# A change to a kernel

A Trainium2 kernel in Tile for eight cores. Each change is traced through the code before it is run; then its result is given, and at the end why.

## The inputs

From the reference program:

~~~python
kernel_name = 'mk_xattn_seq_d1_seqx_r2_03d48e'
~~~

The reference program's inputs, by name, type and shape, before any split over the cores:

~~~text
x: bfloat16 [4, 1024, 1024]
ctx_2048: bfloat16 [4, 1601, 1024]
mask_Bx1xSxS2_ff0: bfloat16 [4, 1, 1024, 1601]
L0_xattn_Wq: bfloat16 [1024, 1024]
L0_xattn_bq: bfloat16 [1024]
L0_xattn_Wk: bfloat16 [1024, 256]
L0_xattn_bk: bfloat16 [256]
L0_xattn_Wv: bfloat16 [1024, 256]
L0_xattn_bv: bfloat16 [256]
L0_xattn_Wo: bfloat16 [1024, 1024]
L0_xattn_bo: bfloat16 [1024]
L0_xattn_gamma: bfloat16 [1024]
L0_xattn_beta: bfloat16 [1024]
~~~

## The kernel

This version passes the check below.

~~~python
from contextlib import ExitStack
from concourse import bass, mybir
from concourse.libnrt import PhysicalAddress, logical_to_physical_core_id
from concourse.kernels.custom_comms.mesh import tile_mesh_allgather_device
from concourse.masks import make_identity
from concourse.replica_groups import get_dma_mask_from_physical
F32 = mybir.dt.float32
BF16 = mybir.dt.bfloat16
AF = mybir.ActivationFunctionType
ALU = mybir.AluOpType
P = 128
S = 1601
NS = 13
H = 1024
LB = 4
EPS = 1e-6
NARMS = 128
PB = 22
PB2 = 17
SCALE = 32 ** -0.5
RZ_LO, RZ_HI = 1e-30, 1e20
MASK_OFF, MASK_LO, MASK_HI = -300.0, -60.0, 20.0
def input_shard_spec():
    return {
        "x": (("core_a", "core_b"), "hbm", None),
        "ctx_2048": (("core_a", "core_b"), None, None),
        "mask_Bx1xSxS2_ff0": (("core_a", "core_b"), None, "hbm", None),
    }
def rows(s):
    return min(P, S - s * P)
def kernel(tc, ins, outs):
    nc = tc.nc
    x = ins["x"][0]
    ctx = ins["ctx_2048"][0]
    mask = ins["mask_Bx1xSxS2_ff0"][0, 0]
    wq, wk, wv, wo = (ins["L0_xattn_W" + c] for c in "qkvo")
    bq, bk, bv, bo = (ins["L0_xattn_b" + c] for c in "qkvo")
    gamma, beta = ins["L0_xattn_gamma"], ins["L0_xattn_beta"]
    out = outs[0]
    outer = ExitStack()
    es = ExitStack()
    with outer:
        const = outer.enter_context(tc.sbuf_pool(name="const", bufs=1))
        late = outer.enter_context(ExitStack())
        ec = es.enter_context
        outer.push(es)
        two = ec(tc.sbuf_pool(name="two", bufs=2))
        four = ec(tc.sbuf_pool(name="four", bufs=4))
        pp = ec(tc.sbuf_pool(name="pp", bufs=PB))
        ps_s = ec(tc.psum_pool(name="ps_s", bufs=3))
        ps_m = ec(tc.psum_pool(name="ps_m", bufs=1))
        x_sb = const.tile([P, LB, H], BF16, name="x_sb")
        wqp = const.tile([P, 2, 8, 4, P], BF16, name="wqp")
        wk_sb = const.tile([P, 8, 256], BF16, name="wk_sb")
        wv_sb = const.tile([P, 8, 256], BF16, name="wv_sb")
        brow = const.tile([10, P], BF16, name="brow")
        bvb = const.tile([P, 256], BF16, name="bvb")
        ctxT = const.tile([P, 8, NS * P], BF16, name="ctxT")
        KT = const.tile([P, 2, NS * P], BF16, name="KT")
        V = const.tile([P, NS, 8, 34], BF16, name="V")
        biasc = const.tile([P, 10], F32, name="biasc")
        mhalf = const.tile([P, 1], F32, name="mhalf")
        epst = const.tile([P, 1], F32, name="epst")
        rzall = const.tile([P, LB, 32], F32, name="rzall")
        mok = const.tile([P, 2, LB, 2], F32, name="mok")
        mcnt = const.tile([P, 3, LB, 2], F32, name="mcnt")
        ones = const.tile([P, 1], BF16, name="ones")
        warm = const.tile([P, 512], BF16, name="warm")
        flags = const.tile([1, 8, 16], F32, name="flags")
        ident = const.tile([P, P], BF16, name="ident")
        blocks = [(0, P), (P, P), (2 * P, P), (3 * P, 64), (3 * P + 64, 64)]
        NB = len(blocks)
        recv = [nc.dram_tensor(f"recv{i}", [8, n, H], BF16) for i, (_, n) in enumerate(blocks)]
        cc = ec(tc.collective(replica_groups=[list(range(8))], shared_outs=[r[:] for r in recv] + [flags[:]], sems=NB + 7))
        ec(tc.manual_schedule())
        early = ExitStack()
        outer.push(early)
        pp2 = early.enter_context(tc.sbuf_pool(name="pp2", bufs=PB2, side="right"))
        ps2 = ExitStack()
        outer.push(ps2)
        ps_x = [ps2.enter_context(tc.psum_pool(name="ps_x", bufs=1))]
        x_r = x.rearrange("(b p) h -> p b h", p=P)
        wq_r = wq[:, :].rearrange("(k p) n -> p k n", p=P)
        wk_r = wk[:, :].rearrange("(k p) n -> p k n", p=P)
        wv_r = wv[:, :].rearrange("(k p) n -> p k n", p=P)
        wo_r = wo[:, :].rearrange("(k p) n -> p k n", p=P)
        ld = nc.sync.dma_start
        ctx_nat = {}
        mask_nat = {}
        wq_st = {}
        def load_ctx(s):
            t = pp2.tile([P, H], BF16, name="q")
            ctx_nat[s] = t
            n = rows(s)
            ld(out=t[:n, :], in_=ctx[s * P : s * P + n, :])
        def load_mask(lb):
            t = two.tile([P, S], BF16, name="maskn")
            mask_nat[lb] = t
            ld(out=t[:], in_=mask[lb * P : (lb + 1) * P, :])
        def load_x(lb):
            ld(out=x_sb[:, lb, :], in_=x_r[:, lb, :])
        def load_wq(c, i):
            t = pp2.tile([P, H], BF16, name="q")
            wq_st[c, i] = t
            ld(out=t[:].rearrange("p (k n) -> p k n", k=2), in_=wq_r[:, 2 * i : 2 * i + 2, c * 512 : c * 512 + 512])
        def perm_wq(c, k, op):
            op(wqp[:, c, k].rearrange("p g (j d) -> p g j d", j=4), wq_st[c, k // 2][:, (k % 2) * 512 : (k % 2) * 512 + 512].rearrange("p (j g d) -> p g j d", j=4, g=4))
        ld(out=brow[0:4, :].rearrange("g (j d) -> g j d", j=4), in_=bq[0:512].rearrange("(j g d) -> g j d", j=4, g=4))
        ld(out=brow[4:8, :].rearrange("g (j d) -> g j d", j=4), in_=bq[512:1024].rearrange("(j g d) -> g j d", j=4, g=4))
        ld(out=brow[8:10, :], in_=bk[:].rearrange("(c n) -> c n", c=2))
        load_ctx(0)
        ld(out=wk_sb[:], in_=wk_r)
        load_x(0)
        for i in range(4):
            load_wq(0, i)
        load_ctx(1)
        load_mask(0)
        load_ctx(2)
        load_ctx(3)
        load_ctx(4)
        ld(out=bvb[:], in_=bv[None, :].to_broadcast([P, 256]))
        ld(out=wv_sb[:], in_=wv_r)
        for s in range(5, 9):
            load_ctx(s)
        load_x(1)
        for i in range(4):
            load_wq(1, i)
        nc.vector.memset(warm[:], 0.0)
        make_identity(nc, ident[:])
        nc.vector.memset(V[:, :, :, 32:33], 1.0)
        nc.vector.memset(mhalf[:], -0.5)
        nc.vector.memset(ones[:], 1.0)
        nc.vector.memset(epst[:], EPS)
        xT = {}
        QT = {}
        emT = {}
        onat = {}
        flip = [0]
        now = [-1]
        def misc(shape, dt):
            flip[0] ^= 1
            pool = ps_x[0] if ps_x and flip[0] else ps_m
            return pool.tile(shape, dt, name="m")
        def chunks(n, cost, fn):
            return [(cost, lambda i=i: fn(i)) for i in range(n)]
        def warmup(n):
            t = ps_s.tile([P, 2, 512], F32, name="s")
            for i in range(n):
                nc.tensor.matmul(t[:, i % 2, :], warm[:, 0:P], warm[:], start=True, stop=True)
        def bias_item():
            t = misc([P, 10], BF16)
            nc.tensor.transpose(t[:], brow[:], ident[:10, :10])
            nc.vector.tensor_copy(biasc[:], t[:])
        def xt_item(lb, op=nc.vector.tensor_copy):
            def f(i):
                t = misc([P, 8, P], BF16)
                for k in range(8):
                    nc.tensor.transpose(t[:, k, :], x_sb[:, lb, k * P : (k + 1) * P], ident[:])
                xT[lb] = four.tile([P, 8, P], BF16, name="xT")
                op(xT[lb][:], t[:])
            return chunks(1, 1024, f)
        def ct_item(s, op=nc.vector.tensor_copy):
            def f(i):
                n = rows(s)
                t = misc([P, 8, P], BF16)
                src = ctx_nat.pop(s)
                for k in range(8):
                    nc.tensor.transpose(t[:, k, :n], src[:n, k * P : (k + 1) * P], ident[:n, :n])
                op(ctxT[:, :, s * P : s * P + n], t[:, :, :n])
            return chunks(1, 1024, f)
        def q_item(lb, c):
            st = {}
            def f(i):
                if i == 0:
                    st["t"] = misc([P, 4, P], F32)
                t = st["t"]
                for k in (2 * i, 2 * i + 1):
                    for g in range(4):
                        nc.tensor.matmul(t[:, g, :], wqp[:, c, k, g, :], xT[lb][:, k, :], start=(g == 0 and k == 0), stop=(g == 3 and k == 7))
                if i == 3:
                    q = two.tile([P, 4, P], BF16, name="QT", bufs=3)
                    QT[lb, c] = q
                    nc.vector.tensor_tensor(q[:], t[:], biasc[:, 4 * c : 4 * c + 4, None].to_broadcast([P, 4, P]), ALU.add)
            return chunks(4, 1024, f)
        def qg_item(lb, c, g):
            def f(i):
                t = misc([P, P], F32)
                for k in range(8):
                    nc.tensor.matmul(t[:], wqp[:, c, k, g, :], xT[lb][:, k, :], start=k == 0, stop=k == 7)
                if g == 0:
                    QT[lb, c] = two.tile([P, 4, P], BF16, name="QT", bufs=3)
                nc.vector.tensor_scalar(QT[lb, c][:, g, :], t[:], biasc[:, 4 * c + g : 4 * c + g + 1], None, ALU.add)
            return chunks(1, 1024, f)
        def k_item(ss, c):
            st = {}
            def f(i):
                if i == 0:
                    st["t"] = misc([P, 4, P], F32)
                t = st["t"]
                s = ss[i]
                n = rows(s)
                for k in range(8):
                    nc.tensor.matmul(t[:, i, :n], wk_sb[:, k, c * P : (c + 1) * P], ctxT[:, k, s * P : s * P + n], start=(i == 0 and k == 0), stop=(i == len(ss) - 1 and k == 7))
                if i == len(ss) - 1:
                    w = sum(rows(a) for a in ss)
                    nc.vector.tensor_scalar(KT[:, c, ss[0] * P : ss[0] * P + w], t[:].rearrange("p a b -> p (a b)")[:, 0:w], biasc[:, 8 + c : 9 + c], None, ALU.add)
            return chunks(len(ss), 1024, f)
        v_done = {}
        def v_item(ss, c):
            st = {}
            def f(i):
                if i == 0:
                    st["t"] = misc([P, 4, P], F32)
                t = st["t"]
                s = ss[i]
                n = rows(s)
                for k in range(8):
                    nc.tensor.matmul(t[:n, i, :], ctxT[:, k, s * P : s * P + n], wv_sb[:, k, c * P : (c + 1) * P], start=(i == 0 and k == 0), stop=(i == len(ss) - 1 and k == 7))
                if i == len(ss) - 1:
                    m = len(ss)
                    nc.vector.tensor_tensor(
                        V[:n, ss[0] : ss[0] + m, 4 * c : 4 * c + 4, 0:32],
                        t[:n, 0:m, :].rearrange("p a (h d) -> p a h d", h=4),
                        bvb[:n, None, c * P : (c + 1) * P].to_broadcast([n, m, P]).rearrange("p a (h d) -> p a h d", h=4),
                        ALU.add,
                    )
                    v_done.update({(x, c): now[0] for x in ss})
            return chunks(len(ss), 1024, f)
        def m_item(lb, half):
            def f(i):
                if half == 0:
                    emT[lb] = four.tile([P, NS, P], BF16, name="emT")
                ss = list(range(0, 8)) if half == 0 else list(range(8, NS))
                t = misc([P, 8, P], BF16)
                for i, s in enumerate(ss):
                    n = rows(s)
                    nc.tensor.transpose(t[:n, i, :], mask_nat[lb][:, s * P : s * P + n], ident[:])
                if half == 0:
                    nc.scalar.activation(emT[lb][:, 0:8, :], t[:], AF.Exp)
                else:
                    nc.scalar.activation(emT[lb][:, 8:12, :], t[:, 0:4, :], AF.Exp)
                    nc.scalar.activation(emT[lb][:65, 12, :], t[:65, 4, :], AF.Exp)
            return chunks(1, 1024 if half == 0 else 640, f)
        def mask_range(lb, i):
            hf, kind = divmod(i, 3)
            m = mask_nat[lb][:, hf * 801 : min(S, hf * 801 + 801)]
            d = two.tile([P, 801], BF16, name="mscr", bufs=1)[:, 0 : min(801, S - hf * 801)]
            acc = mcnt[:, kind, lb, hf : hf + 1]
            if kind == 0:
                nc.vector.tensor_scalar(d, m, MASK_LO, 0.0, ALU.is_lt, ALU.add, accum_out=acc)
            elif kind == 1:
                nc.vector.tensor_scalar(d, m, MASK_OFF, 0.0, ALU.is_le, ALU.add, accum_out=acc)
            else:
                nc.vector.tensor_scalar(d, m, MASK_HI, 0.0, ALU.is_gt, ALU.add, accum_out=acc)
        def mask_ok():
            nc.vector.tensor_tensor(mok[:, 0], mcnt[:, 0], mcnt[:, 1], ALU.is_equal)
            nc.vector.tensor_scalar(mok[:, 1], mcnt[:, 2], 0.0, None, ALU.is_equal)
        phases = [(0, 0, 0, P), (1, 0, 0, P), (2, 0, 0, P), (3, 0, 0, P), (0, 1, 0, P), (1, 1, 0, P), (2, 1, 0, P), (3, 1, 0, 64), (3, 1, 64, 64)]
        steps = []
        for ph, (lb, c, l0, nl) in enumerate(phases):
            w = P // nl
            for s0 in range(0, NS, w):
                steps.append((ph, tuple(range(s0, min(NS, s0 + w)))))
        NT = len(steps)
        first = [min(t for t in range(NT) if steps[t][0] == ph) for ph in range(len(phases))]
        s_ps = {}
        p_sb = {}
        def scores(t):
            ph, ss = steps[t]
            lb, c, l0, nl = phases[ph]
            tl = [ps_s.tile([P, 2, 512], F32, name="s") for _ in range(2)]
            for i, s in enumerate(ss):
                n = rows(s)
                for j in range(4):
                    r = slice(32 * j, 32 * j + 32)
                    q = QT[lb, c][r, :, l0 : l0 + nl]
                    o = tl[j // 2][:n, j % 2, i * 4 * nl : (i + 1) * 4 * nl]
                    if nl == P:
                        q = q.rearrange("p g l -> p (g l)")
                    else:
                        o = o.rearrange("p (g l) -> p g l", g=4)
                    nc.tensor.matmul(o, KT[r, c, s * P : s * P + n], q, start=i == 0, stop=i == len(ss) - 1)
            s_ps[t] = tl
        def expo(t, h):
            ph, ss = steps[t]
            nl = phases[ph][3]
            n = rows(ss[0])
            w = len(ss) * 4 * nl
            pool = pp2 if (t < NS and h == 1) else pp
            p = pool.tile([P, 2, 512], BF16, name="q" if pool is pp2 else "p")
            p_sb[t, h] = p
            if w == 512:
                nc.scalar.activation(p[:n].rearrange("p a l -> p (a l)"), s_ps[t][h][:n].rearrange("p a l -> p (a l)"), AF.Exp, scale=SCALE)
            else:
                nc.scalar.activation(p[:n, :, 0:w], s_ps[t][h][:n, :, 0:w], AF.Exp, scale=SCALE)
        def on_pool(t, h):
            return h == 1 and t < NT - 8 and (t < 13 or t % 2 == 1)
        def mult(t, h):
            ph, ss = steps[t]
            lb, c, l0, nl = phases[ph]
            p = p_sb[t, h]
            eng = nc.gpsimd if on_pool(t, h) else nc.vector
            n = rows(ss[0])
            if nl == P:
                v = p[:n].rearrange("p a (g l) -> p (a g) l", l=P)
                eng.tensor_tensor(v, v, emT[lb][:n, ss[0], None, :].to_broadcast([n, 8, P]), ALU.mult)
            else:
                for i, s in enumerate(ss):
                    v = p[:n, :, i * 256 : i * 256 + 256].rearrange("p a (g l) -> p a g l", g=4)
                    eng.tensor_tensor(v, v, emT[lb][:n, s, None, None, l0 : l0 + nl].to_broadcast([n, 2, 4, nl]), ALU.mult)
        av_ps = {}
        av_done = {}
        def av_chunk(ph, h, t):
            lb, c, l0, nl = phases[ph]
            ss = steps[t][1]
            half = nl < P
            slot = (ph, 0) if half else (ph, h)
            opening = t == first[ph] and (h == 0 or not half)
            closing = ss[-1] == NS - 1 and (h == 1 or not half)
            if opening:
                av_ps[slot] = av_pool[0].tile([P, 8, 33], F32, name="m")
            a = av_ps[slot]
            p = p_sb.pop((t, h))
            pf = p[:].rearrange("p a l -> p (a l)")
            for si, s in enumerate(ss):
                n = rows(s)
                for i in range(4 if half else 8):
                    jj = i // 2 if half else i // 4
                    o = jj * 512 + si * 256 + (i % 2) * P if half else i * P
                    to = 4 * h + i if half else i
                    nc.tensor.matmul(
                        a[:, to, :],
                        pf[:n, o : o + P],
                        V[:n, s, 4 * c + 2 * h + jj, 0:33],
                        start=opening and si == 0 and i == 0,
                        stop=closing and si == len(ss) - 1 and i == (3 if half else 7),
                    )
            if closing:
                if half:
                    o = onat[lb, l0] = L["two"].tile([P, 8, 32], BF16, name="onh")[:]
                    rz = rzall[:, lb, 16 + l0 // 8 : 24 + l0 // 8, None]
                else:
                    if lb not in onat:
                        onat[lb] = four.tile([P, 32, 32], BF16, name="onat")
                    h0 = 16 * c + 8 * h
                    o = onat[lb][:, h0 : h0 + 8, :]
                    rz = rzall[:, lb, h0 : h0 + 8, None]
                nc.vector.reciprocal(rz, a[:, :, 32:33])
                nc.vector.tensor_tensor(o, a[:, :, 0:32], rz.to_broadcast([P, 8, 32]), ALU.mult)
                av_done[ph, 1 if half else h] = now[0]
        oT = {}
        yt = {}
        stt = {}
        L = {}
        def open_late():
            early.close()
            L["one"] = lp = late.enter_context(tc.sbuf_pool(name="late", bufs=1, side="right"))
            L["two"] = late.enter_context(tc.sbuf_pool(name="late2", bufs=2, side="right"))
            for nm, shape in (("wo", [P, 8, H]), ("bo", [P, H]), ("ga", [P, H]), ("be", [P, H])):
                L[nm] = lp.tile(shape, BF16, name="l_" + nm)
            ld(out=L["wo"][:], in_=wo_r)
            L["wop"] = lp.tile([P, 2, 2, H], BF16, name="l_wop")
            wo_p = wo[:, :].rearrange("(h jj gp g2 d) n -> h jj gp d g2 n", h=4, jj=2, gp=2, g2=2)
            for h in range(2):
                for jj in range(2):
                    for gp in range(2):
                        p0 = jj * 64 + gp * 32
                        ld(out=L["wop"][p0 : p0 + 32, h], in_=wo_p[2 + h, jj, gp])
            for nm, src in (("bo", bo), ("ga", gamma), ("be", beta)):
                ld(out=L[nm][:], in_=src[None, :].to_broadcast([P, H]))
        def ot_item(lb, k0, k1):
            def f(i):
                if lb not in oT:
                    oT[lb] = L["two"].tile([P, 8, P], BF16, name="oT")
                t = misc([P, 8, P], BF16)
                o = onat[lb][:].rearrange("p h d -> p (h d)")
                for k in range(k0, k1):
                    nc.tensor.transpose(t[:, k - k0, :], o[:, k * P : (k + 1) * P], ident[:])
                nc.vector.tensor_copy(oT[lb][:, k0:k1, :], t[:, 0 : k1 - k0, :])
            return chunks(1, 128 * (k1 - k0), f)
        def oth(key, t, op):
            oT[key] = L["two"].tile([P, 2, P], BF16, name="oTh")
            o = onat[key].rearrange("p h d -> p (h d)")
            for h in range(2):
                nc.tensor.transpose(t[:, h, :], o[:, h * P : (h + 1) * P], ident[:])
            op(oT[key][:], t[:, 0:2, :])
        def oth_item(key):
            return chunks(1, 256, lambda i: oth(key, misc([P, 8, P], BF16), nc.vector.tensor_copy))
        def oph_mm(o, key, h, hf, stop):
            for g2 in range(2):
                nc.tensor.matmul(o, oT[key][:, h, g2 * 64 : g2 * 64 + 64], L["wop"][:, h, g2, hf * 512 : hf * 512 + 512], start=False, stop=stop and g2 == 1)
        def xb_pre(lb):
            yt[lb] = two.tile([P, H], F32, name="yt", bufs=1)
            nc.gpsimd.tensor_tensor(yt[lb][:], x_sb[:, lb, :], L["bo"][:], ALU.add)
        def op_item(lb, hf):
            st = {}
            cs = slice(hf * 512, hf * 512 + 512)
            def f(i):
                if i == 0:
                    st["t"] = misc([P, 512], F32)
                t = st["t"]
                for k in (2 * i, 2 * i + 1):
                    nc.tensor.matmul(t[:], oT[lb][:, k, :], L["wo"][:, k, cs], start=k == 0, stop=k == 7)
                if i == 3:
                    if hf == 0:
                        stt[lb] = two.tile([P, 2, 6], F32, name="stt")
                    nc.vector.tensor_tensor(yt[lb][:, cs], t[:], yt[lb][:, cs], ALU.add)
                    nc.vector.bn_stats(stt[lb][:, hf, :], yt[lb][:, cs])
                    if hf == 1:
                        finish(lb, lb, P)
            return chunks(4, 1024, f)
        yc = {}
        def pre_item(hf):
            lb = LB - 1
            st = {}
            cs = slice(hf * 512, hf * 512 + 512)
            def f(i):
                if i == 0:
                    st["t"] = misc([P, 512], F32)
                t = st["t"]
                if i == 0:
                    nc.tensor.matmul(t[:], ident[:], x_sb[:, lb, cs], start=True, stop=False)
                    nc.tensor.matmul(t[:], ident[:], L["bo"][:, cs], start=False, stop=False)
                else:
                    for k in (2 * i - 2, 2 * i - 1):
                        nc.tensor.matmul(t[:], oT[lb][:, k, :], L["wo"][:, k, cs], start=False, stop=k == 3)
                if i == 2:
                    if hf == 0:
                        yc["hi"] = L["one"].tile([P, H], BF16, name="ychi")
                        yc["lo"] = L["one"].tile([P, H], BF16, name="yclo")
                    nc.vector.tensor_copy(yc["hi"][:, cs], t[:])
                    nc.vector.tensor_tensor(yc["lo"][:, cs], t[:], yc["hi"][:, cs], ALU.subtract)
            return chunks(3, 1024, f)
        def yc_add(o, l0, hf):
            cs = slice(hf * 512, hf * 512 + 512)
            nc.tensor.matmul(o, ident[:, l0 : l0 + 64], yc["hi"][:, cs], start=True, stop=False)
            nc.tensor.matmul(o, ident[:, l0 : l0 + 64], yc["lo"][:, cs], start=False, stop=False)
        def oph_item(l0, hf):
            key = (LB - 1, l0)
            st = {}
            cs = slice(hf * 512, hf * 512 + 512)
            def f(i):
                if i == 0:
                    st["t"] = misc([P, 512], F32)
                    yc_add(st["t"][:64], l0, hf)
                    return
                t = st["t"]
                oph_mm(t[:64], key, i - 1, hf, i == 2)
                if i == 2:
                    if hf == 0:
                        stt[key] = two.tile([P, 2, 6], F32, name="stt")
                        yt[key] = two.tile([P, H], F32, name="yt", bufs=1)
                    nc.vector.tensor_copy(yt[key][:64, cs], t[:64])
                    nc.vector.bn_stats(stt[key][:64, hf, :], yt[key][:64, cs])
                    if hf == 1:
                        finish(key, LB - 1, 64)
            return chunks(3, 1024, f)
        def moments(key, n):
            mv = two.tile([P, 2], F32, name="mv")
            nc.vector.bn_aggr(mv[:n], stt[key][:n].rearrange("p a b -> p (a b)"))
            ve = two.tile([P, 1], F32, name="ve")
            nc.vector.tensor_scalar(ve[:n], mv[:n, 1:2], EPS, None, ALU.add)
            rs = two.tile([P, 1], F32, name="rs")
            nc.gpsimd.tensor_tensor(rs[:n], ve[:n], mhalf[:n], ALU.pow)
            return mv, rs
        dveq = []
        def finish(key, blk, n):
            y = yt[key]
            ob = L["two"].tile([P, H], BF16, name="ob")
            st = {}
            def mom():
                st["m"] = moments(key, n)
            def center(cs):
                nc.vector.scalar_tensor_tensor(y[:n, cs], y[:n, cs], st["m"][0][:n, 0:1], L["ga"][:n, cs], ALU.subtract, ALU.mult)
            def shift(cs):
                nc.vector.scalar_tensor_tensor(ob[:n, cs], y[:n, cs], st["m"][1][:n, 0:1], L["be"][:n, cs], ALU.mult, ALU.add)
            dveq.append(mom)
            for f in (center, shift):
                for cs in (slice(0, 512), slice(512, 1024)):
                    dveq.append(lambda f=f, cs=cs: f(cs))
            dveq.append(lambda: gather(blk, ob))
        def gather(blk, ob):
            r0, n = blocks[blk]
            last = blk == NB - 1
            for arm in tc.SwitchCoreId([mybir.EngineType.Pool, mybir.EngineType.SP], n=NARMS):
                rank = arm.logical % 8
                first_id = arm.logical - rank
                phys = [logical_to_physical_core_id(first_id + r, arm.node_id_4, trn_type="TRN2") for r in range(8)]
                masks = [get_dma_mask_from_physical(phys[r], phys[0]) for r in range(8)]
                if rank == 0:
                    nc.sync.dma_start(out=out[0, r0 : r0 + n, :], in_=ob[:n])
                    if blk == 0:
                        cc.wait_entry_barrier(synchronizes=[recv[blk][:]])
                    if not last:
                        total = sum(bin(m).count("1") for m in masks[1:])
                        cc.wait_inc(cc.sems[blk], total, acquire=[recv[blk][:]])
                    for r in range(1, 8):
                        if last:
                            cc.wait_inc(cc.sems[blk + r - 1], bin(masks[r]).count("1"), acquire=[recv[blk][r]])
                        b = (r % 2) * 512 + r0
                        nc.sync.dma_start(out=out[r // 2, b : b + n, :], in_=recv[blk][r])
                else:
                    to = PhysicalAddress.from_phys(phys[0])
                    sem = cc.sems[blk + rank - 1 if last else blk]
                    cc.remote_dma(recv[blk][rank], ob[:n], remote_sem=sem, pid=to.pnc, routing_id=to.rid, dma_engine_mask=masks[rank])
        def true_max_path():
            with ExitStack() as fs:
                fe = fs.enter_context
                sb = fe(tc.sbuf_pool(name="f_sb", bufs=2))
                psa = fe(tc.psum_pool(name="f_psa", bufs=4))
                psb = fe(tc.psum_pool(name="f_psb", bufs=2))
                fe(tc.manual_schedule())
                mine = nc.dram_tensor("f_mine", [LB * P, H], BF16)
                every = nc.dram_tensor("f_every", [8 * LB * P, H], BF16)
                for lb in range(LB):
                    mk = sb.tile([P, S], BF16, name="mk")
                    nc.sync.dma_start(out=mk[:], in_=mask[lb * P : (lb + 1) * P, :])
                    t = psa.tile([P, 8, P], BF16, name="pa")
                    for k in range(8):
                        nc.tensor.transpose(t[:, k, :], x_sb[:, lb, k * P : (k + 1) * P], ident[:])
                    xt = sb.tile([P, 8, P], BF16, name="xt")
                    nc.vector.tensor_copy(xt[:], t[:])
                    on = sb.tile([P, 32, 32], BF16, name="on")
                    for c in range(2):
                        t = psa.tile([P, 4, P], F32, name="pa")
                        for g in range(4):
                            for k in range(8):
                                nc.tensor.matmul(t[:, g, :], wqp[:, c, k, g, :], xt[:, k, :], start=(g == 0 and k == 0), stop=(g == 3 and k == 7))
                        q = sb.tile([P, 4, P], BF16, name="q")
                        nc.vector.tensor_tensor(q[:], t[:], biasc[:, 4 * c : 4 * c + 4, None].to_broadcast([P, 4, P]), ALU.add)
                        for j in range(4):
                            for g in range(4):
                                r = slice(32 * j, 32 * j + 32)
                                sc = sb.tile([P, S], F32, name="sc")
                                for s0 in range(0, S, 512):
                                    n = min(512, S - s0)
                                    t = psa.tile([P, 512], F32, name="pa")
                                    nc.tensor.matmul(t[:, :n], q[r, g, :], KT[r, c, s0 : s0 + n], start=True, stop=True)
                                    nc.vector.scalar_tensor_tensor(sc[:, s0 : s0 + n], t[:, :n], SCALE, mk[:, s0 : s0 + n], ALU.mult, ALU.add)
                                top = sb.tile([P, 1], F32, name="top")
                                nc.vector.tensor_reduce(top[:], sc[:], mybir.AxisListType.X, ALU.max, negate=True)
                                pr = sb.tile([P, S], BF16, name="pr")
                                nc.scalar.activation(pr[:], sc[:], AF.Exp, bias=top[:])
                                pT = sb.tile([P, NS, P], BF16, name="pT")
                                for ss in (range(0, 8), range(8, NS)):
                                    t = psa.tile([P, 8, P], BF16, name="pa")
                                    for i, s in enumerate(ss):
                                        n = rows(s)
                                        nc.tensor.transpose(t[:n, i, :], pr[:, s * P : s * P + n], ident[:])
                                        nc.vector.tensor_copy(pT[:n, s, :], t[:n, i, :])
                                a = psb.tile([P, 33], F32, name="pb")
                                for s in range(NS):
                                    n = rows(s)
                                    nc.tensor.matmul(a[:], pT[:n, s, :], V[:n, s, 4 * c + j, 0:33], start=s == 0, stop=s == NS - 1)
                                rz = sb.tile([P, 1], F32, name="rz")
                                nc.vector.reciprocal(rz[:], a[:, 32:33])
                                nc.vector.tensor_scalar(on[:, 16 * c + 4 * j + g, :], a[:, 0:32], rz[:], None, ALU.mult)
                    t = psa.tile([P, 8, P], BF16, name="pa")
                    for k in range(8):
                        nc.tensor.transpose(t[:, k, :], on[:].rearrange("p h d -> p (h d)")[:, k * P : (k + 1) * P], ident[:])
                    ot = sb.tile([P, 8, P], BF16, name="ot")
                    nc.vector.tensor_copy(ot[:], t[:])
                    y = sb.tile([P, H], F32, name="y")
                    st = sb.tile([P, 2, 6], F32, name="st")
                    nc.vector.tensor_tensor(y[:], x_sb[:, lb, :], L["bo"][:], ALU.add)
                    for hf in range(2):
                        cs = slice(hf * 512, hf * 512 + 512)
                        t = psa.tile([P, 512], F32, name="pa")
                        for k in range(8):
                            nc.tensor.matmul(t[:], ot[:, k, :], L["wo"][:, k, cs], start=k == 0, stop=k == 7)
                        nc.vector.tensor_tensor(y[:, cs], t[:], y[:, cs], ALU.add)
                        nc.vector.bn_stats(st[:, hf, :], y[:, cs])
                    mv = sb.tile([P, 2], F32, name="mv")
                    nc.vector.bn_aggr(mv[:], st[:].rearrange("p a b -> p (a b)"))
                    rs = sb.tile([P, 1], F32, name="rs")
                    nc.vector.tensor_scalar(rs[:], mv[:, 1:2], EPS, None, ALU.add)
                    nc.gpsimd.tensor_tensor(rs[:], rs[:], mhalf[:], ALU.pow)
                    nc.vector.scalar_tensor_tensor(y[:], y[:], mv[:, 0:1], L["ga"][:], ALU.subtract, ALU.mult)
                    ob = sb.tile([P, H], BF16, name="ob")
                    nc.vector.scalar_tensor_tensor(ob[:], y[:], rs[:, 0:1], L["be"][:], ALU.mult, ALU.add)
                    nc.sync.dma_start(out=mine[lb * P : (lb + 1) * P, :], in_=ob[:])
                tile_mesh_allgather_device(tc, every[:], mine[:], replica_groups=[list(range(8))])
                nc.sync.dma_start(out=out[:, :, :].rearrange("b l h -> (b l) h"), in_=every[:])
        def send_flag():
            z = rzall[:].rearrange("p a h -> p (a h)")
            n = LB * 32
            okm = two.tile([P, 2 * n + 4 * LB], F32, name="yt", bufs=1)
            g = nc.gpsimd
            g.tensor_scalar(okm[:, 0:n], z, RZ_LO, None, ALU.is_ge)
            g.tensor_scalar(okm[:, n : 2 * n], z, RZ_HI, None, ALU.is_le)
            g.tensor_copy(okm[:, 2 * n : 2 * n + 4 * LB], mok[:].rearrange("p a b c -> p (a b c)"))
            ok = const.tile([P, 1], F32, name="ok")
            nc.vector.tensor_reduce(ok[:], okm[:], mybir.AxisListType.X, ALU.min)
            okb = const.tile([P, 1], BF16, name="okb")
            g.tensor_copy(okb[:], ok[:])
            t = ps_m.tile([1, 1], F32, name="m")
            nc.tensor.matmul(t[:], okb[:], ones[:], start=True, stop=True)
            mine = const.tile([1, 16], F32, name="mine")
            nc.scalar.copy(mine[:], t[:].to_broadcast([1, 16]))
            cc.remote_dma_broadcast_einops(flags[:], mine[:], remote_sem=cc.sems[NB + 6], repeat="R p f -> S p R f")
        def recv_flag():
            cc.wait_inc(cc.sems[NB + 6], 16, acquire=[flags[:]])
            low = const.tile([1, 1], F32, name="low")
            nc.vector.tensor_reduce(low[:], flags[:, :, 0], mybir.AxisListType.X, ALU.min)
            bad = const.tile([1, 1], mybir.dt.int32, name="bad")
            nc.gpsimd.tensor_scalar(bad[:], low[:], float(P), None, ALU.is_lt)
            return bad
        def run(item):
            for _, f in item:
                f()
        warmup(10)
        bias_item()
        run(ct_item(0))
        run(k_item([0], 0))
        run(xt_item(0))
        for k in range(8):
            perm_wq(0, k, nc.vector.tensor_copy if k % 2 == 0 else nc.scalar.copy)
        run(q_item(0, 0))
        scores(0)
        work = []
        def add(e, d, item, ready=None):
            work.append([e, d, item, ready])
        add(0, 0, ct_item(1))
        add(0, 0, k_item([1], 0))
        add(0, 0, ct_item(2))
        for t in range(11):
            add(t, t, k_item([t + 2], 0))
            if t + 3 < NS:
                add(t, t, ct_item(t + 3))
            if t == 4:
                add(t, t + 1, xt_item(1))
            if t in (5, 6, 8, 9):
                add(t, t + 1, qg_item(1, 0, (5, 6, 8, 9).index(t)))
            if t in (3, 7, 10):
                add(t, 99, v_item([(3, 7, 10).index(t)], 0))
        add(11, 12, m_item(1, 0))
        add(11, 13, m_item(1, 1))
        for ss in ((3, 4), (5, 6), (7, 8), (9, 10), (11,), (12,)):
            add(11, 99, v_item(ss, 0))
        add(16, 23, xt_item(2))
        add(17, 24, q_item(2, 0))
        add(22, 25, m_item(2, 0))
        add(22, 26, m_item(2, 1))
        quads = [(0, 1, 2, 3), (4, 5, 6, 7), (8, 9, 10, 11), (12,)]
        add(26, 40, k_item(quads[0], 1))
        add(27, 36, xt_item(3))
        add(27, 37, q_item(3, 0))
        add(27, 40, k_item(quads[1], 1))
        add(34, 38, m_item(3, 0))
        add(34, 39, m_item(3, 1))
        add(28, 45, k_item(quads[2], 1))
        add(28, 48, k_item(quads[3], 1))
        add(36, 50, q_item(0, 1))
        for q4 in quads:
            add(36, 62, v_item(q4, 1))
        add(54, 63, q_item(1, 1))
        def done(ph):
            return lambda: av_done.get((ph, 1), 999) < now[0]
        add(60, 76, q_item(2, 1))
        add(65, 999, ot_item(0, 0, 8), done(4))
        add(65, 999, op_item(0, 0), done(4))
        add(65, 999, op_item(0, 1), done(4))
        add(73, 89, q_item(3, 1))
        add(74, 999, ot_item(3, 0, 4))
        add(74, 999, pre_item(0))
        add(74, 999, pre_item(1))
        for ph, lb in ((5, 1), (6, 2)):
            add(first[ph + 1], 999, ot_item(lb, 0, 8), done(ph))
            add(first[ph + 1], 999, op_item(lb, 0), done(ph))
            add(first[ph + 1], 999, op_item(lb, 1), done(ph))
        add(first[8], 999, oth_item((3, 0)), done(7))
        add(first[8], 999, oph_item(0, 0), lambda: done(7)() and not dveq)
        add(first[8], 999, oph_item(0, 1), done(7))
        av = []
        for ph in range(9):
            mine = [t for t in range(NT) if steps[t][0] == ph]
            if phases[ph][3] == P:
                av += [(ph, h, t) for h in range(2) for t in mine]
            else:
                av += [(ph, h, t) for t in mine for h in range(2)]
        side = {}
        def at(t, f, *a):
            side.setdefault(t, []).append((f, a))
        for s in range(9, NS):
            at(s - 8, load_ctx, s)
        for i in range(6):
            at(12 + i, mask_range, 0, i)
        at(4, load_mask, 1)
        for i in range(8):
            at(14 + i, perm_wq, 1, i, nc.vector.tensor_copy)
        at(12, load_x, 2)
        at(12, load_x, 3)
        for i in range(6):
            at(21 + i, mask_range, 1, i)
        at(18, load_mask, 2)
        for i in range(6):
            at(31 + i, mask_range, 2, i)
        at(28, load_mask, 3)
        for i in range(6):
            at(44 + i, mask_range, 3, i)
        at(51, mask_ok)
        for t, lb in ((63, 0), (77, 1), (90, 2)):
            at(t, xb_pre, lb)
        av_pool = []
        AV_START = 12
        def v_ok(a, t):
            return v_done.get((steps[a[2]][1][-1], phases[a[0]][1]), 999) < t
        def av_ready(a, t):
            ph, h, ta = a
            lag = 4 if on_pool(ta, h) else 3
            if t >= NT - 6:
                lag = 2
            return t >= AV_START and ta + lag <= t and v_ok(a, t) and (ta != first[ph] or (phases[ph][3] < P and h == 1) or max(av_done.values(), default=-1) < t)
        def run_av(t, n):
            used = 0
            while av and n > 0 and av_ready(av[0], t):
                if not av_pool:
                    ps2.close()
                    ps_x.clear()
                    av_pool.append(ec(tc.psum_pool(name="ps_a", bufs=1)))
                av_chunk(*av.pop(0))
                used += 264
                n -= 1
            return used
        def step_work(t, budget):
            now[0] = t
            for f, a in side.get(t, ()):
                f(*a)
            ended = 0
            for _ in range(2 if t >= first[7] else 1):
                if dveq:
                    dveq.pop(0)()
            backlog = len(p_sb)
            left = budget - run_av(t, 2 if backlog < 18 else 3 if backlog < 26 else 4)
            while work:
                e, d, item, ready = work[0]
                late_ = any(w[1] <= t for w in work)
                if not late_ and (e > t or left < 512 or (ready and not ready()) or ended >= (3 if ps_x else 1)):
                    break
                c, f = item.pop(0)
                f()
                left -= c
                if not item:
                    work.pop(0)
                    ended += 1
            if left > 264:
                run_av(t, int(left // 264))
        def p_room(t, h):
            cap = PB - 1
            while sum(1 for k in p_sb if not (k[0] < NS and k[1] == 1)) >= cap and not (t < NS and h == 1):
                if av and v_ok(av[0], 998):
                    if not av_pool:
                        run_av(t, 1)
                    else:
                        av_chunk(*av.pop(0))
                else:
                    run(work.pop(0)[2])
        for t in range(NT):
            if t == 40:
                open_late()
            p_room(t, 0)
            expo(t, 0)
            if t > 0:
                mult(t - 1, 1)
            step_work(t, 2200)
            if t + 1 < NT:
                scores(t + 1)
            p_room(t, 1)
            expo(t, 1)
            if t == 0:
                run(m_item(0, 0))
                run(m_item(0, 1))
            mult(t, 0)
        mult(NT - 1, 1)
        lb = LB - 1
        key = (lb, 64)
        while work or dveq:
            while dveq:
                dveq.pop(0)()
            if work:
                run(work.pop(0)[2])
        sq = two.tile([P, 1], F32, name="sq")
        nc.scalar.activation(sq[:], epst[:], AF.Sqrt)
        yp = ps_s.tile([P, 2, 512], F32, name="s")
        for hf in range(2):
            yc_add(yp[:64, hf, :], 64, hf)
        while av:
            av_chunk(*av.pop(0))
        oth(key, ps_s.tile([P, 8, P], BF16, name="s"), nc.scalar.copy)
        stt[key] = two.tile([P, 2, 6], F32, name="stt")
        for hf in range(2):
            for h in range(2):
                oph_mm(yp[:64, hf, :], key, h, hf, h == 1)
            nc.vector.bn_stats(stt[key][:64, hf, :], yp[:64, hf, :])
        mv = two.tile([P, 2], F32, name="mv")
        nc.vector.bn_aggr(mv[:64], stt[key][:64].rearrange("p a b -> p (a b)"))
        sd = two.tile([P, 1], F32, name="sd")
        nc.scalar.activation(sd[:64], mv[:64, 1:2], AF.Sqrt, bias=epst[:64])
        rs = two.tile([P, 1], F32, name="rs")
        nc.vector.reciprocal(rs[:64], sd[:64])
        nm = two.tile([P, 1], F32, name="nm")
        nc.vector.scalar_tensor_tensor(nm[:64], mv[:64, 0:1], -1.0, rs[:64], ALU.mult, ALU.mult)
        ob = L["two"].tile([P, H], BF16, name="ob")
        nn = L["two"].tile([P, H], BF16, name="oT")
        y = two.tile([P, H], F32, name="yt", bufs=1)
        A, B, C = slice(0, 448), slice(448, 768), slice(768, 1024)
        yf = yp[:64].rearrange("p a b -> p (a b)")
        nc.scalar.activation(nn[:64, C], yf[:, C], AF.Identity, scale=rs[:64, 0:1], bias=nm[:64, 0:1])
        nc.scalar.activation(nn[:64, 512:768], yf[:, 512:768], AF.Identity, scale=rs[:64, 0:1], bias=nm[:64, 0:1])
        nc.scalar.activation(nn[:64, 448:512], yf[:, 448:512], AF.Identity, scale=rs[:64, 0:1], bias=nm[:64, 0:1])
        nc.gpsimd.tensor_tensor(nn[:64, C], nn[:64, C], L["ga"][:64, C], ALU.mult)
        nc.gpsimd.tensor_tensor(ob[:64, C], nn[:64, C], L["be"][:64, C], ALU.add)
        nc.vector.scalar_tensor_tensor(y[:64, A], yf[:, A], mv[:64, 0:1], L["ga"][:64, A], ALU.subtract, ALU.mult)
        nc.vector.scalar_tensor_tensor(ob[:64, A], y[:64, A], rs[:64, 0:1], L["be"][:64, A], ALU.mult, ALU.add)
        nc.vector.tensor_tensor(nn[:64, B], nn[:64, B], L["ga"][:64, B], ALU.mult)
        nc.vector.tensor_tensor(ob[:64, B], nn[:64, B], L["be"][:64, B], ALU.add)
        gather(NB - 1, ob)
        send_flag()
        bad = recv_flag()
        es.close()
        unsafe = nc.values_load(bad[0:1, 0:1], min_val=0, max_val=1, skip_runtime_bounds_check_because="the comparison yields 0 or 1")
        with tc.If(unsafe != 0):
            true_max_path()
~~~

## The check

Each version is built for the chip and then run in the instruction-level simulator with its race detector on. The run must end, and the outputs must be finite and agree with the reference within bounds. A version can fail by a data race, a semaphore race, a deadlock, NaN or inf, wrong values, a read of memory that it has not written, or a refusal by the build. The simulator fills memory that was never written with NaN and refuses most reads of bytes that still belong to an earlier tile. Tile gives a tile its slot at its first write; tiles of one tag take their slots in the order in which the code first writes them, while other ready work may be reordered; a deadlock over slots is found when the kernel is built.

## Change 1, to the kernel above

~~~diff
--- before.py
+++ after.py
@@ -65,7 +65,7 @@
         mok = const.tile([P, 2, LB, 2], F32, name="mok")
         mcnt = const.tile([P, 3, LB, 2], F32, name="mcnt")
         ones = const.tile([P, 1], BF16, name="ones")
-        warm = const.tile([P, 512], BF16, name="warm")
+        okm = const.tile([P, 2 * LB * 32 + 4 * LB], F32, name="okm")
         flags = const.tile([1, 8, 16], F32, name="flags")
         ident = const.tile([P, P], BF16, name="ident")
         blocks = [(0, P), (P, P), (2 * P, P), (3 * P, 64), (3 * P + 64, 64)]
@@ -125,7 +125,8 @@
         load_x(1)
         for i in range(4):
             load_wq(1, i)
-        nc.vector.memset(warm[:], 0.0)
+        warm = pp2.tile([P, H], BF16, name="q")[:, 0:512]
+        nc.vector.memset(warm, 0.0)
         make_identity(nc, ident[:])
         nc.vector.memset(V[:, :, :, 32:33], 1.0)
         nc.vector.memset(mhalf[:], -0.5)
@@ -146,7 +147,7 @@
         def warmup(n):
             t = ps_s.tile([P, 2, 512], F32, name="s")
             for i in range(n):
-                nc.tensor.matmul(t[:, i % 2, :], warm[:, 0:P], warm[:], start=True, stop=True)
+                nc.tensor.matmul(t[:, i % 2, :], warm[:, 0:P], warm, start=True, stop=True)
         def bias_item():
             t = misc([P, 10], BF16)
             nc.tensor.transpose(t[:], brow[:], ident[:10, :10])
@@ -581,29 +582,41 @@
                     nc.sync.dma_start(out=mine[lb * P : (lb + 1) * P, :], in_=ob[:])
                 tile_mesh_allgather_device(tc, every[:], mine[:], replica_groups=[list(range(8))])
                 nc.sync.dma_start(out=out[:, :, :].rearrange("b l h -> (b l) h"), in_=every[:])
+        NZ = LB * 32
+        fl = {}
+        def check_z(c0, c1):
+            z = rzall[:].rearrange("p a h -> p (a h)")[:, c0:c1]
+            nc.gpsimd.tensor_scalar(okm[:, c0:c1], z, RZ_LO, None, ALU.is_ge)
+            nc.gpsimd.tensor_scalar(okm[:, NZ + c0 : NZ + c1], z, RZ_HI, None, ALU.is_le)
+        def check_early():
+            check_z(0, NZ - 16)
+            nc.gpsimd.tensor_copy(okm[:, 2 * NZ :], mok[:].rearrange("p a b c -> p (a b c)"))
+            okr = okm[:, 0 : 2 * NZ].rearrange("p (a z) -> p a z", a=2)
+            ok = const.tile([P, 2], F32, name="oke")
+            fl["ok"] = ok
+            nc.vector.tensor_reduce(ok[:, 0:1], okr[:, :, 0 : NZ - 16], mybir.AxisListType.XY, ALU.min)
+            nc.vector.tensor_reduce(ok[:, 1:2], okm[:, 2 * NZ :], mybir.AxisListType.X, ALU.min)
+        def check_last():
+            check_z(NZ - 16, NZ)
+            okr = okm[:, 0 : 2 * NZ].rearrange("p (a z) -> p a z", a=2)
+            okl = const.tile([P, 1], F32, name="okl")
+            nc.vector.tensor_reduce(okl[:], okr[:, :, NZ - 16 : NZ], mybir.AxisListType.XY, ALU.min)
+            nc.vector.tensor_tensor(okl[:], okl[:], fl["ok"][:, 0:1], ALU.mult)
+            okb = const.tile([P, 1], BF16, name="okb")
+            nc.vector.tensor_tensor(okb[:], okl[:], fl["ok"][:, 1:2], ALU.mult)
+            fl["okb"] = okb
         def send_flag():
-            z = rzall[:].rearrange("p a h -> p (a h)")
-            n = LB * 32
-            okm = two.tile([P, 2 * n + 4 * LB], F32, name="yt", bufs=1)
-            g = nc.gpsimd
-            g.tensor_scalar(okm[:, 0:n], z, RZ_LO, None, ALU.is_ge)
-            g.tensor_scalar(okm[:, n : 2 * n], z, RZ_HI, None, ALU.is_le)
-            g.tensor_copy(okm[:, 2 * n : 2 * n + 4 * LB], mok[:].rearrange("p a b c -> p (a b c)"))
-            ok = const.tile([P, 1], F32, name="ok")
-            nc.vector.tensor_reduce(ok[:], okm[:], mybir.AxisListType.X, ALU.min)
-            okb = const.tile([P, 1], BF16, name="okb")
-            g.tensor_copy(okb[:], ok[:])
             t = ps_m.tile([1, 1], F32, name="m")
-            nc.tensor.matmul(t[:], okb[:], ones[:], start=True, stop=True)
+            nc.tensor.matmul(t[:], fl["okb"][:], ones[:], start=True, stop=True)
             mine = const.tile([1, 16], F32, name="mine")
-            nc.scalar.copy(mine[:], t[:].to_broadcast([1, 16]))
+            nc.vector.tensor_copy(mine[:], t[:].to_broadcast([1, 16]))
             cc.remote_dma_broadcast_einops(flags[:], mine[:], remote_sem=cc.sems[NB + 6], repeat="R p f -> S p R f")
         def recv_flag():
             cc.wait_inc(cc.sems[NB + 6], 16, acquire=[flags[:]])
             low = const.tile([1, 1], F32, name="low")
             nc.vector.tensor_reduce(low[:], flags[:, :, 0], mybir.AxisListType.X, ALU.min)
             bad = const.tile([1, 1], mybir.dt.int32, name="bad")
-            nc.gpsimd.tensor_scalar(bad[:], low[:], float(P), None, ALU.is_lt)
+            nc.vector.tensor_scalar(bad[:], low[:], float(P), None, ALU.is_lt)
             return bad
         def run(item):
             for _, f in item:
@@ -699,6 +712,7 @@
         for i in range(6):
             at(44 + i, mask_range, 3, i)
         at(51, mask_ok)
+        at(NT - 4, check_early)
         for t, lb in ((63, 0), (77, 1), (90, 2)):
             at(t, xb_pre, lb)
         av_pool = []
@@ -731,7 +745,7 @@
                 if dveq:
                     dveq.pop(0)()
             backlog = len(p_sb)
-            left = budget - run_av(t, 2 if backlog < 18 else 3 if backlog < 26 else 4)
+            left = budget - run_av(t, 7 if t >= first[6] else 2 if backlog < 18 else 3 if backlog < 26 else 4)
             while work:
                 e, d, item, ready = work[0]
                 late_ = any(w[1] <= t for w in work)
@@ -781,17 +795,18 @@
                 run(work.pop(0)[2])
         sq = two.tile([P, 1], F32, name="sq")
         nc.scalar.activation(sq[:], epst[:], AF.Sqrt)
-        yp = ps_s.tile([P, 2, 512], F32, name="s")
-        for hf in range(2):
-            yc_add(yp[:64, hf, :], 64, hf)
+        yp = [ps_s.tile([P, 2, 512], F32, name="s")[:64, 0, :]]
+        yc_add(yp[0], 64, 0)
         while av:
             av_chunk(*av.pop(0))
+        yp.append(ps_s.tile([P, 2, 512], F32, name="s")[:64, 0, :])
+        yc_add(yp[1], 64, 1)
         oth(key, ps_s.tile([P, 8, P], BF16, name="s"), nc.scalar.copy)
         stt[key] = two.tile([P, 2, 6], F32, name="stt")
         for hf in range(2):
             for h in range(2):
-                oph_mm(yp[:64, hf, :], key, h, hf, h == 1)
-            nc.vector.bn_stats(stt[key][:64, hf, :], yp[:64, hf, :])
+                oph_mm(yp[hf], key, h, hf, h == 1)
+            nc.vector.bn_stats(stt[key][:64, hf, :], yp[hf])
         mv = two.tile([P, 2], F32, name="mv")
         nc.vector.bn_aggr(mv[:64], stt[key][:64].rearrange("p a b -> p (a b)"))
         sd = two.tile([P, 1], F32, name="sd")
@@ -803,21 +818,20 @@
         ob = L["two"].tile([P, H], BF16, name="ob")
         nn = L["two"].tile([P, H], BF16, name="oT")
         y = two.tile([P, H], F32, name="yt", bufs=1)
-        A, B, C = slice(0, 448), slice(448, 768), slice(768, 1024)
-        yf = yp[:64].rearrange("p a b -> p (a b)")
-        nc.scalar.activation(nn[:64, C], yf[:, C], AF.Identity, scale=rs[:64, 0:1], bias=nm[:64, 0:1])
-        nc.scalar.activation(nn[:64, 512:768], yf[:, 512:768], AF.Identity, scale=rs[:64, 0:1], bias=nm[:64, 0:1])
-        nc.scalar.activation(nn[:64, 448:512], yf[:, 448:512], AF.Identity, scale=rs[:64, 0:1], bias=nm[:64, 0:1])
+        A, B, C = slice(0, 512), slice(512, 768), slice(768, 1024)
+        nc.scalar.activation(nn[:64, C], yp[1][:, 256:512], AF.Identity, scale=rs[:64, 0:1], bias=nm[:64, 0:1])
+        nc.scalar.activation(nn[:64, B], yp[1][:, 0:256], AF.Identity, scale=rs[:64, 0:1], bias=nm[:64, 0:1])
         nc.gpsimd.tensor_tensor(nn[:64, C], nn[:64, C], L["ga"][:64, C], ALU.mult)
         nc.gpsimd.tensor_tensor(ob[:64, C], nn[:64, C], L["be"][:64, C], ALU.add)
-        nc.vector.scalar_tensor_tensor(y[:64, A], yf[:, A], mv[:64, 0:1], L["ga"][:64, A], ALU.subtract, ALU.mult)
+        nc.vector.scalar_tensor_tensor(y[:64, A], yp[0], mv[:64, 0:1], L["ga"][:64, A], ALU.subtract, ALU.mult)
         nc.vector.scalar_tensor_tensor(ob[:64, A], y[:64, A], rs[:64, 0:1], L["be"][:64, A], ALU.mult, ALU.add)
         nc.vector.tensor_tensor(nn[:64, B], nn[:64, B], L["ga"][:64, B], ALU.mult)
         nc.vector.tensor_tensor(ob[:64, B], nn[:64, B], L["be"][:64, B], ALU.add)
+        check_last()
         gather(NB - 1, ob)
         send_flag()
         bad = recv_flag()
         es.close()
         unsafe = nc.values_load(bad[0:1, 0:1], min_val=0, max_val=1, skip_runtime_bounds_check_because="the comparison yields 0 or 1")
-        with tc.If(unsafe != 0):
+        with tc.If(unsafe != 0, preferred_fallthrough_block=False):
             true_max_path()
~~~

### Trace

1. Hunks in order.
 - (a) `warm` leaves `const`; `okm` [P, 264] F32 enters it.
 - (b) `warm` becomes a slice of a `pp2` tile of tag "q", first written by `nc.vector.memset(warm, 0.0)` after the loads.
 - (c) The warm-up matmuls read the slice.
 - (d) The flag check splits into `check_z`, `check_early` and `check_last`, with new `oke` and `okl`; the copy into `mine` and the comparison into `bad` move to VectorE.
 - (e) `check_early` is scheduled at step NT - 4.
 - (f) The AV allowance becomes 7 from `first[6]`.
 - (g) `yp` becomes two tiles of tag "s", each using one 512-column half.
 - (h) The tail slices A, B and C follow those halves; `check_last` precedes `gather`.
 - (i) `tc.If` gains `preferred_fallthrough_block=False`.

2. Hunk (a), space. `warm` took 1024 bytes per partition and `okm` takes 1056. `oke` and `okl` replace `ok`, so with 32-byte padding the growth is about 64 bytes.
 The sum, padded:
 - `const` before the change, late tiles included: 76704.
 - `pp`: 22 * 2048 = 45056.
 - `two`: 6464 + 3072 + 1632 + 4096 + 128 + 384 = 15776.
 - `four`: 8192 + 13312 + 8192 = 29696.
 - Right side after `open_late`: 34816 + 10240 = 45056.
 The total is 212288, and 212352 with the growth. The Trainium skill's SBUF page leaves about 208 KiB, or 212992 bytes. The space closes by this sum, narrowly; any scratch of `make_identity` is not printed.

3. Hunk (b), the "q" tag. The pool is `pp2 = ...sbuf_pool(name="pp2", bufs=PB2, side="right")` with `PB2 = 17`. The first writes of this tag, in code order:
 - `load_ctx(0)`: 1.
 - `load_wq(0, i)` for i = 0..3: 2 to 5.
 - `load_ctx(1)`: 6. `load_mask(0)` uses "maskn" in `two`, so it does not count.
 - `load_ctx(2)`, `(3)`, `(4)`: 7, 8, 9.
 - `for s in range(5, 9)`: 10 to 13.
 - `load_wq(1, i)` for i = 0..3: 14 to 17.
 Then comes `warm = pp2.tile([P, H], BF16, name="q")[:, 0:512]` with its memset: number 18. All 17 slots are taken by tiles whose first writes precede it. Does any of them come free before the memset must run?

4. Readers of each earlier tile, to see what releases it.
 - `ctx_nat[0]` is read only by the transposes of `ct_item(0)`, issued by `run(ct_item(0))`. This stands after `warmup(10)` and `bias_item()`.
 - `wq_st[0, i]` is read by `perm_wq(0, k, ...)` for k = 2i and 2i+1. Even k uses `nc.vector.tensor_copy` and odd k uses `nc.scalar.copy`. So every one of these four tiles has a VectorE reader that stands after the memset on the VectorE queue.
 - `ctx_nat[1]` to `ctx_nat[8]` are read by `ct_item(s)` from `work`, later still on TensorE.
 - `wq_st[1, i]` is read by `at(14 + i, perm_wq, 1, i, nc.vector.tensor_copy)`, from step 14 on.
 So each of the 17 tiles has a reader issued after the memset or after the warm-up; none is released earlier.

5. Does TensorE have a way to reach the transposes of `ctx_nat[0]` first? The kernel enters `ec(tc.manual_schedule())` before these instructions, so the printed order is the order of each queue. On TensorE the first instructions are the ten `nc.tensor.matmul(t[:, i % 2, :], warm[:, 0:P], warm, ...)`, which need the memset's data. Next is the transpose of `brow`, then the eight transposes of `ct_item(0)`. The Trainium skill's TensorE page says that matmuls start and complete in program order and that only weight loads are pulled ahead. A transpose is a matmul, so it cannot overtake the warm-up.

6. The cycle, followed with numbers. The memset of tile 18 needs a slot, and the oldest is that of `ctx_nat[0]`. That slot needs the eight transposes of `ct_item(0)`. Those stand behind the ten warm-up matmuls on TensorE. The matmuls read `warm` and need the memset. The cycle closes on itself. Taking another slot instead does not open it: a `wq_st[0, i]` slot needs a VectorE copy queued behind the memset on the same engine, and the remaining context tiles need later transposes. If `make_identity` also writes on VectorE behind the memset, the transposes lack `ident` as well, but the cycle exists without that.

7. Was the same need absent before? Previously `warm` was a `const` tile with its own slot, and the eighteenth "q" tile was `load_ctx(9)` at step 1, after `ct_item(0)` had run. So 17 exactly covered the loads ahead of `warmup`. The moved line is the one that exceeds it.

8. Hunk (d), operands. The GpSimd operations in `check_z` read `rzall` and write `okm`, both SBUF, so its lack of PSUM access is respected. `nc.vector.tensor_copy(mine[:], t[:].to_broadcast([1, 16]))` has one PSUM input, in F32, which VectorE may read. `okm` columns: 0..111 and 128..239 early, 112..127 and 240..255 late, 256..263 from `mok`. The early reduce reads 0..111 of each half, the late one 112..127. Both match their writes.

9. Hunk (e), freshness. NT = 7 * 13 + 7 + 7 = 105, so `check_early` runs at step 101. It reads `rzall` columns 0..111, written by phases 0 to 6. The columns 112..127 belong to `lb` 3 with 16 + l0 // 8, that is phases 7 and 8, and are excluded. `first[7]` is 91, and hunk (f) allows 7 AV chunks a step from `first[6]` = 78. Phase 6 closing by 101 looks comfortable, although the exact step was not run by hand; `mask_ok` at 51 precedes.

10. Hunks (g) and (h). Tag "s" has 3 slots of two banks. The tail makes `yp[0]`, `yp[1]` and the tile of `oth`: three, after the score tiles are spent. Each `yp` uses bank 0 of its own tile, with one `start=True` and accumulations after it. The C slice 256:512 and B slice 0:256 of `yp[1]` map to columns 768..1023 and 512..767, consistent with `ga` and `be`. No fault appears. The tail's `y` no longer competes with `okm` for the "yt" slot.

11. Hunk (i). What the keyword `preferred_fallthrough_block` does is not printed; no fault is claimed from it.

12. Weighing. The `warm` tile as eighteenth user of a 17-slot tag, ahead of every release, gives a wait cycle on every schedule that keeps the printed queue order. It is met while the kernel is being built, before any numerical question arises. The narrow space sum and the unseen keyword are only possible faults. The forecast is that the build finds a slot deadlock on `pp2`.

Verdict before the run: it deadlocks (chance of passing: 4 in 100).

### Result

The version deadlocked.

~~~text
concourse.bass_interp.DeadlockException: Deadlock detected!
Tile q_186 (needed by I-187, InstMemset from kernel.py::129) is waiting for a slot of tag 'q' (without tag= or offset=, a tile's tag is its name) of pool 'pp2' (bufs=17); all of that tag's slots are held by q_145, q_149, q_151, q_153, q_155, q_157, q_161, q_163, q_165, q_169, q_171, q_173, q_175, q_178, q_180, q_182, q_184.
If the tiles on a line above must be live at the same time, raise bufs= for their tag or give some of them another tag.
Core 0, ins I-192, InstMemset from kernel.py::131 deadlocked waiting for instruction I-187, InstMemset from kernel.py::129 to start in instruction I-192
Core 0, ins I-193, InstMemset from kernel.py::132 deadlocked waiting for instruction I-192, InstMemset from kernel.py::131 to start in instruction I-193
Core 0, ins I-194, InstMemset from kernel.py::133 deadlocked waiting for instruction I-193, InstMemset from kernel.py::132 to start in instruction I-194
Core 0, ins I-195, InstMemset from kernel.py::134 deadlocked waiting for instruction I-194, InstMemset from kernel.py::133 to start in instruction I-195
Core 0, ins I-197, InstMatmult from kernel.py::150 deadlocked waiting for instruction I-187, InstMemset from kernel.py::129 to complete in instruction I-197
Core 0, ins I-198, InstMatmult from kernel.py::150 deadlocked waiting for instruction I-187, InstMemset from kernel.py::129 to complete in instruction I-198
Core 0, ins I-198, InstMatmult from kernel.py::150 deadlocked waiting for instruction I-197, InstMatmult from kernel.py::150 to start in instruction I-198
Core 0, ins I-199, InstMatmult from kernel.py::150 deadlocked waiting for instruction I-198, InstMatmult from kernel.py::150 to start in instruction I-199
Core 0, ins I-199, InstMatmult from kernel.py::150 deadlocked waiting for instruction I-197, InstMatmult from kernels/tile_own_32f
~~~

## Trying a fix

Steps 3 to 6 of the trace found this fault. The memset I-187 on line 129 is the first write of q_186, the eighteenth tile of tag 'q' in pp2 (bufs=17), and q_145 to q_184 are the seventeen loads counted there. I-197, a warm-up matmul on line 150, waits for it.

~~~diff
--- before.py
+++ after.py
@@ -126,5 +126,5 @@
         for i in range(4):
             load_wq(1, i)
-        warm = pp2.tile([P, H], BF16, name="q")[:, 0:512]
+        warm = pp.tile([P, 2, 512], BF16, name="p")[:, 0, :]
         nc.vector.memset(warm, 0.0)
         make_identity(nc, ident[:])
~~~

Tag 'p' of pp has 22 slots and no tile before expo(0, 0), so the memset gets one at once. The shape equals the tag's, and no space is added. The slot returns after warmup(10), long before 22 softmax tiles are live, and the loads fit the 17 slots again. Left are the 212352 of 212992 bytes, the unseen keyword of tc.If, and the new AV pace; traced by hand, phase 6 closes near step 94, before check_early at 101. Chance of passing: 84 in 100.

The patched version passed the check.

The run confirms the cure: the memset finds a free slot and the check passes, in the simulator, not on a chip. The patch moves only the tile and keeps the rest of change 1. The forecast's "212352 of 212992 bytes" is false: `okm` has 272 columns, so the sum is 212384. The closing of phase 6 near step 94 was not shown by the run.

## Why change 1 failed

The rule that decides the case is in the check's text: a tile takes its slot at its first write, and tiles of one tag are first written in code order. A write that finds no free slot waits for a holder's last reader, here queued behind that write on VectorE or behind the warm-up matmuls that wait for it on TensorE. Before the change `warm` had a place of its own in `const`, so the warm-up needed no slot of tag "q".

On a chip. The build stops while the instructions are being ordered, so no program exists and nothing reaches a chip.

The trace in hindsight. Steps 3 to 6 decided it, and their count of earlier writers holds.

Steps 1, 2 and 8 are false on the size of `okm`: `2 * LB * 32 + 4 * LB` is 256 + 16 = 272 columns, not 264. It takes 1088 bytes, the growth is about 96 bytes and the sum 212384, still under about 212,800; the columns from `mok` are 256..271. Step 7 is false at "the eighteenth "q" tile was `load_ctx(9)` at step 1": `expo(0, 1)` takes a `pp2` tile named "q" at step 0, before `load_ctx(9)`. That tile too comes after `ct_item(0)`, so the conclusion of step 7 stands.

Step 2 rested on padding and on the unprinted scratch of `make_identity`; the patched version keeps the same `okm`, so its pass settles the space doubt for the build. Step 11 left the keyword of `tc.If` open, and step 9 did not run the AV order by hand; with both in place the patched version passes in the simulator, which tested neither alone.

To carry over. When a buffer moves into a rotating tag, count the tiles of that tag first written before it against `bufs`, then, if none is left, check whether the last readers of some holder can finish without the new tile's first write, either ahead of it on its queue or without standing behind an instruction that waits for it.
